# A change to a kernel

A Trainium2 kernel in raw Bass. Each change is traced through the code before it is run; then its result is given, and at the end why.

## The inputs

From the reference program:

~~~python
kernel_name = 'mk_gps_d1_gnn_r8_bff6d9'
~~~

The reference program's inputs, by name, type and shape:

~~~text
x: float32 [384, 1024]
src: int32 [12288]
dst: int32 [12288]
edge_type_5: int32 [12288]
L0_gnn_edge_type_weights: float32 [4]
L0_gnn_wq: float32 [1024, 1024]
L0_gnn_bq: float32 [1024]
L0_gnn_wk: float32 [1024, 1024]
L0_gnn_bk: float32 [1024]
L0_gnn_wv: float32 [1024, 1024]
L0_gnn_bv: float32 [1024]
L0_gnn_wiq: float32 [1024, 1024]
L0_gnn_biq: float32 [1024]
L0_gnn_wik: float32 [1024, 1024]
L0_gnn_bik: float32 [1024]
L0_gnn_wiv: float32 [1024, 1024]
L0_gnn_biv: float32 [1024]
L0_gnn_wo: float32 [1024, 1024]
L0_gnn_bo: float32 [1024]
L0_mix_Wq: float32 [1024, 1024]
L0_mix_bq: float32 [1024]
L0_mix_Wk: float32 [1024, 1024]
L0_mix_bk: float32 [1024]
L0_mix_Wv: float32 [1024, 1024]
L0_mix_bv: float32 [1024]
L0_mix_Wo: float32 [1024, 1024]
L0_mix_bo: float32 [1024]
L0_ffn_base_W: float32 [1024, 1024]
L0_ffn_base_b: float32 [1024]
L0_ffn_disc_mu: float32 [8, 1024]
L0_ffn_disc_sigma: float32 [8, 1024]
L0_ffn_down_W: float32 [8, 1024, 64]
L0_ffn_down_b: float32 [8, 64]
L0_ffn_up_W: float32 [8, 64, 1024]
L0_ffn_up_b: float32 [8, 1024]
L0_ffn_conv_W: float32 [8, 1024, 1024]
L0_ffn_conv_b: float32 [8, 1024]
~~~

## The kernel

This version passes the check below. Parts that the changes do not touch are left out, as marked.

~~~python
from contextlib import ExitStack
import concourse.bass as bass
from concourse import mybir
F32 = mybir.dt.float32
F32R = mybir.dt.float32r
I32 = mybir.dt.int32
U32 = mybir.dt.uint32
ALU = mybir.AluOpType
ACT = mybir.ActivationFunctionType
X = mybir.AxisListType.X
ds = bass.ds
P = 128
N = 384
D = 1024
NT = N // P
KB = D // P
HD = 64
HALF = 512
# ... lines 19 to 25 left out
EXPERTS = 8
R = 64
# ... lines 28 to 30 left out
SLOTS = 3
A_BASE = [4 * m for m in range(4)]
JOBS = 40
def slot_use(r):
    return r % SLOTS, (16, 16, 0)[r % SLOTS] + r // SLOTS
V2_JOBS = ((0, 1, 2, 3), (5, 6, 7, 8))
K2_FIRST = 4
# ... lines 38 to 54 stand in the diff
    with ExitStack() as ctx:
        def sb(name, shape, dt):
            return ctx.enter_context(nc.sbuf_tensor(name, shape, dt))
        def sem(name):
            return ctx.enter_context(nc.semaphore(name))
        key_dram = nc.dram_tensor("key_dram", [CH, P], F32, kind="Internal").ap()
        tables = [nc.dram_tensor(f"table{g}", [N * N, 1], F32, kind="Internal").ap() for g in range(STREAMS)]
        raw = [sb(f"raw{s}", [P, D], F32) for s in range(SLOTS)]
        w_hi = [sb(f"w_hi{s}", [P, D], F32R) for s in range(SLOTS)]
        w_lo = [sb(f"w_lo{s}", [P, D], F32R) for s in range(SLOTS)]
        xT = [sb(f"xT_{c}", [P, KB, N], F32R) for c in ("hi", "lo")]
        T0 = [sb(f"T0_{c}", [P, KB, N], F32R) for c in ("hi", "lo")]
        T1 = [sb(f"T1_{c}", [P, KB, N], F32R) for c in ("hi", "lo")]
        T2 = [sb(f"T2_{c}", [P, KB, N], F32R) for c in ("hi", "lo")]
        Q2 = sb("Q2", [P, KB, N], F32)
        V2 = sb("V2", [P, KB, N], F32)
        mask = sb("mask", [P, NT, N], F32)
        U = sb("U", [P, 6 * D], F32)
        x_rows = U[:, 0:NT * D].rearrange("p (t d) -> p t d", t=NT)
# ... lines 74 to 87 left out
        probT = [sb(f"probT_{c}", [P, NT, N], F32R) for c in ("hi", "lo")]
# ... lines 89 to 93 left out
        ones_f32 = cst[:, C_ONE:C_ONE + P]
# ... lines 95 to 109 left out
        where = sb("where", [P, CH], I32)
        stats = sb("stats", [P, NT, 2, 6], F32)
        mv = sb("mv", [P, NT, 2], F32)
        rstd = sb("rstd", [P, 4, NT], F32)
        smax = sb("smax", [P, 2, NT], F32)
# ... lines 115 to 122 stand in the diff
        conv_row = k2f[:, 0:D]
        raw_down = k2f[:, D:D + KB * R].rearrange("p (k r) -> p k r", k=KB)
        raw_up = k2f[:, D + 512:D + 512 + KB * R].rearrange("p (k r) -> p k r", k=KB)
        raw_upb = k2f[:, 2 * D:2 * D + KB]
        raw_downb = k2f[:, 2 * D + 8:2 * D + 9]
        h_low = k2f[:, 2 * D + 16:2 * D + 16 + N]
# ... lines 129 to 149 stand in the diff
        edges_in = sem("edges_in")
        x_in = [sem(f"x_in{t}") for t in range(NT)]
# ... lines 152 to 156 left out
        norm_step = sem("norm_step")
# ... lines 158 to 176 left out
        vs_ready = sem("vs_ready")
# ... lines 178 to 182 left out
        score_read = sem("score_read")
# ... lines 184 to 187 left out
        prob_turned = sem("prob_turned")
        pT_hi = sem("pT_hi")
        pT_ready = sem("pT_ready")
        pv_done = sem("pv_done")
# ... lines 192 to 194 left out
        ol_ready = sem("ol_ready")
# ... lines 196 to 199 left out
        feat_ready = sem("feat_ready")
# ... lines 201 to 204 left out
        ml_ready = sem("ml_ready")
        rows_in = sem("rows_in")
        xr_in = sem("xr_in")
        res_ready = sem("res_ready")
        c_done = sem("c_done")
        x2_ready = sem("x2_ready")
        x2n_ready = sem("x2n_ready")
        x2n_mid = sem("x2n_mid")
        x2_turned = sem("x2_turned")
        x2_hi = sem("x2_hi")
# ... lines 215 to 220 stand in the diff
        small_in = sem("small_in")
        convb_in = sem("convb_in")
# ... lines 223 to 226 left out
        aug_zero = sem("aug_zero")
# ... lines 228 to 231 left out
        hT_ready = sem("hT_ready")
        pc_hi = sem("pc_hi")
        pc_ready = sem("pc_ready")
# ... lines 235 to 239 left out
        def _(sp):
            def load_weights(slot, use, src):
                sp.wait_ge(lo_ready[slot], use + 1)
                sp.dma_start(raw[slot][:], src).then_inc(w_in[slot], 16)
            for t in range(NT):
                sp.dma_start(x_rows[:, t, :], x[t * P:(t + 1) * P, :]).then_inc(x_in[t], 16)
            for m in range(4):
                with sp.Fori(0, KB // 2) as i:
# ... lines 248 to 250 left out
                    for s in range(2):
                        sp.wait_ge(key_out, 16)
                        sp.wait_ge(xt_done, NT)
                        sp.wait_ge(where_ready, i * 2 + (8 * m + s + 1))
                        sp.dma_start(key_row[:, s, :],
                                     key_dram[ds(i * 2 * CJ + CJ * (8 * m + s), CJ), :]
                                     .rearrange("c e -> (c e)").partition_broadcast(P)
# ... lines 258 to 265 stand in the diff
            sp.dma_start(raw_up, upT[ds(expert, 1)].rearrange("a p k r -> (a p) k r")).then_inc(small_in, 16)
# ... lines 267 to 277 stand in the diff
                    sp.wait_ge(y_ready, half * NT + t + 1)
                    sp.dma_start(out[t * P:(t + 1) * P, c], x_rows[:, t, c]).then_inc(stored, 16)
            sp.wait_ge(stored, 16 * 2 * NT)
        @block.gpsimd
        def _(pool):
            def split_lo(slot, use):
# ... lines 284 to 290 stand in the diff
                pool.memset(tiny[:, n:n + 1], 0.0).then_inc(s, k)
            pool.memset(Q2[:, 0:2 * NT, :], ABSENT).then_inc(blanked, 1)
# ... lines 293 to 305 left out
            for g, into in enumerate([mask[:]] + later):
                pool.wait_ge(scattered[g], 16 * (DEEP + 1))
# ... lines 308 to 319 stand in the diff
                act.wait_ge(w_in[slot], use * 16 + 16)
                act.wait_ge(w_used[slot], use + 1)
                act.activation(w_hi[slot][:], raw[slot][:], ACT.Copy).then_inc(hi_ready[slot], 1)
            def guess_rstd(n):
                t = n % NT
                act.wait_ge(var_ready, n + 1)
# ... lines 326 to 340 stand in the diff
            act.dma_start(erow_i, edge_rows).then_inc(edges_in, 16)
            act.dma_start(ecol_i, edge_cols).then_inc(edges_in, 16)
            act.dma_start(bias[:], bias_cols).then_inc(const_in, 16)
            act.dma_start(disc_in[:], disc).then_inc(const_in, 16)
            norm_rows(0, xn_mid)
            split_hi(0, 0)
            for t in range(NT):
                act.wait_ge(xt_turned, t + 1)
                src, r = turned(t)
                act.activation(xT[0][:, :, r], src, ACT.Copy).then_inc(xt_hi, 1)
# ... lines 351 to 355 left out
            for m in range(4):
# ... lines 357 to 360 left out
                with act.Fori(0, KB // 2) as i:
                    for s in range(2):
                        split_hi(1 - s, A_BASE[m] + i + s)
                        act.wait_ge(w_used[s], A_BASE[m] + i + 2)
# ... lines 365 to 372 left out
            def v2_out(half):
                slot, use = slot_use(V2_JOBS[half][3])
# ... lines 375 to 378 left out
            def k2_hi(j, r):
                slot, use = slot_use(r)
# ... lines 381 to 396 left out
            def pair(j):
                rk, rq, rm, rv = pair_jobs(j)
                last = j == KB - 1
# ... lines 400 to 409 left out
                def square(dst, bank, n, r):
                    slot, use = slot_use(r)
                    act.wait_ge(w_used[slot], use + 2)
                    act.activation(dst, PS[:, bank, 0:N], ACT.Square,
                                   bias=bias[:, n * KB + j:n * KB + j + 1]).then_inc(sq_done, 1)
                if j:
                    act.wait_ge(pv_done, 2 * j)
                act.activation(vs[:, :, :, 0:HD],
                               v2_rows[:, :, j * P:(j + 1) * P].rearrange("p t (h d) -> p t h d", h=2),
                               ACT.Copy).then_inc(vh_ready, 1)
# ... lines 420 to 431 left out
                if j:
                    out_hi(j - 1)
                    act.wait_ge(feat_ready, j)
                square(sq_q, 1, 6, rq)
# ... lines 436 to 441 stand in the diff
                act.activation(sq_q, sq_q, ACT.Exp, scale=-0.5).then_inc(feat_exp, 1)
# ... lines 443 to 448 stand in the diff
                    act.wait_ge(ml_ready, j)
                act.activation(mix_v, PS[:, 1, 0:N], ACT.Identity,
                               bias=bias[:, 8 * KB + j:8 * KB + j + 1]).then_inc(mixv_ready, 1)
            def pv_copy(j, h):
                act.wait_ge(pv_done, j * 2 + (h + 1))
                rows_in_psum = slice(64 * (1 - h), 64 * (1 - h) + 64)
                act.activation(pv_low[64 * h:64 * h + 64, :], PS[rows_in_psum, 7, 0:N],
                               ACT.Copy).then_inc(pv_copied, 1)
            def mix_hi(j):
                act.wait_ge(mix_ready, j + 2)
                act.activation(T2[0][:, j, :], mix_v, ACT.Copy).then_inc(mh_ready, 1)
            def out_hi(j):
                act.wait_ge(o_summed, j * 2 + 3)
                act.activation(T0[0][:, j, :], attn_o, ACT.Copy).then_inc(oh_ready, 1)
            for j in range(KB):
                pair(j)
# ... lines 465 to 493 stand in the diff
            def step(ins):
# ... lines 495 to 504 stand in the diff
            def row_norm(which, t, done):
                v, y, z, m = (rstd[:, c, t:t + 1] for c in range(4))
                dve.wait_ge(rstd_guess, NT * which + t + 1)
                step(dve.reciprocal(y, y))
                step(dve.tensor_tensor(z, y, y, ALU.mult))
                step(dve.tensor_tensor(z, z, v, ALU.mult))
                step(dve.tensor_scalar(z, z, -0.5, 1.5, ALU.mult, ALU.add))
# ... lines 512 to 531 stand in the diff
            dve.wait_ge(prep, 1)
            dve.tensor_tensor(ew_t[:, 0:4], ew_t[:, 0:4], ew[:], ALU.min).then_inc(prep, 1)
            dve.tensor_scalar(ew_t[:, 4:8], ew[:], 0.0, None, ALU.max).then_inc(prep, 1)
            def split_weights(slot, use):
                dve.wait_ge(hi_ready[slot], use + 1)
                dve.tensor_tensor(w_lo[slot][:], raw[slot][:], w_hi[slot][:].bitcast(F32),
                                  ALU.subtract).then_inc(lo_ready[slot], 1)
# ... lines 539 to 542 left out
            dve.scalar_tensor_tensor(out=erow[:, 0:P], in0=erow[:, 0:P], scalar=float(N), in1=erow[:, P:2 * P],
                                     op0=ALU.mult, op1=ALU.add).then_inc(key_calc, 1)
            for t in range(NT):
                dve.wait_ge(xt_hi, t + 1)
                src, r = turned(t)
                dve.tensor_tensor(xT[1][:, :, r], src, xT[0][:, :, r].bitcast(F32),
                                  ALU.subtract).then_inc(xt_done, 1)
            split_weights(0, 0)
            dve.wait_ge(aprep, 2)
            dve.tensor_tensor(ew[:], ew_t[:, 0:4], ew_t[:, 4:8], ALU.add).then_inc(prep, 1)
# ... lines 553 to 555 left out
            dve.scalar_tensor_tensor(out=ekey[:], in0=src_c, scalar=float(N), in1=dst_c,
                                     op0=ALU.mult, op1=ALU.add).then_inc(prep, 1)
# ... lines 558 to 574 left out
            def two_jobs(m, i):
                dst = [T0, T1, T2, None][m]
                splits_before = 8 * m
                for s in range(2):
# ... lines 579 to 581 left out
                    for c in range(CJ):
                        if c:
                            dve.wait_ge(dup_ready, job * CJ + c)
                        dve.scalar_tensor_tensor(
                            out=key_junk, in0=key_row[:, s, c * P:(c + 1) * P],
                            scalar=ekey[:, ds(ch0 + c, 1)], in1=tri, op0=ALU.is_equal, op1=ALU.mult,
                            accum_out=dup[:, ds(ch0 + c, 1)]).then_inc(dup_ready, 1)
# ... lines 589 to 641 left out
            def pv_sum(j, h):
                r = slice(64 * h, 64 * h + 64)
                dve.wait_ge(pv_copied, j * 2 + (h + 1))
                dve.scalar_tensor_tensor(out=attn_o[r, :], in0=PS[r, 7, 0:N],
                                         scalar=bias[r, 5 * KB + j:5 * KB + j + 1], in1=pv_low[r, :],
                                         op0=ALU.add, op1=ALU.add).then_inc(o_summed, 1)
            def mix_lo(j):
                dve.wait_ge(mh_ready, j + 1)
                dve.tensor_tensor(T2[1][:, j, :], mix_v, T2[0][:, j, :].bitcast(F32),
                                  ALU.subtract).then_inc(ml_ready, 1)
            def out_lo(j):
                dve.wait_ge(oh_ready, j + 1)
                dve.tensor_tensor(T0[1][:, j, :], attn_o, T0[0][:, j, :].bitcast(F32),
                                  ALU.subtract).then_inc(ol_ready, 1)
            def pair(j):
                last = j == KB - 1
                ahead = [slot_use(9 + 4 * j + n) for n in range(1, 5)]
# ... lines 659 to 665 stand in the diff
                    dve.wait_ge(score_read, j * 6 + (3 * h + 4))
                    dve.tensor_scalar(nmax[:, h, :], smax[:, h, :], -SCALE, None, ALU.mult).then_inc(nmax_ready, 1)
# ... lines 668 to 674 left out
                def turned_lo(h):
                    for t in range(NT):
                        dve.wait_ge(pT_hi, j * 6 + (3 * h + t + 1))
                        dve.tensor_tensor(probT[1][:, t, :], PS[:, TURN_BANKS[h][t], 0:N],
                                          probT[0][:, t, :].bitcast(F32), ALU.subtract).then_inc(pT_ready, 1)
# ... lines 680 to 691 left out
                dve.tensor_tensor(vs[:, :, :, HD:P],
                                  v2_rows[:, :, j * P:(j + 1) * P].rearrange("p t (h d) -> p t h d", h=2),
                                  vs[:, :, :, 0:HD].bitcast(F32), ALU.subtract).then_inc(vs_ready, 1)
# ... lines 695 to 701 left out
                dve.tensor_tensor(sq_q, sq_q, sq_k, ALU.add).then_inc(sq_summed, 1)
# ... lines 703 to 705 left out
                dve.tensor_tensor(feat[1], sq_q, feat[0].bitcast(F32), ALU.subtract).then_inc(feat_ready, 1)
# ... lines 707 to 710 left out
            for j in range(KB):
                pair(j)
# ... lines 713 to 761 stand in the diff
                                         moments[:, 1, k:k + 1]).then_inc(moment_done, 1)
            ls = [0]
            def lstep(ins):
# ... lines 765 to 771 stand in the diff
            m1 = moments[:, 3:4, :].broadcast_to([P, EXPERTS, KB])
            lstep(dve.tensor_tensor(dterm[:, 3], dterm[:, 0], m2, ALU.mult))
            lstep(dve.tensor_tensor(dterm[:, 4], dterm[:, 1], m1, ALU.mult))
            lstep(dve.tensor_tensor(dterm[:, 3], dterm[:, 3], dterm[:, 4], ALU.add))
            lstep(dve.tensor_tensor(dterm[:, 3], dterm[:, 3], dterm[:, 2], ALU.add))
            lstep(dve.tensor_reduce(loss[:, 0, :], dterm[:, 3], X, ALU.add))
            dve.wait_ge(loss_sum, 1)
            lstep(dve.tensor_copy(loss[:, 1, :], PS[:, 7, 0:EXPERTS]))
            lstep(dve.tensor_reduce(loss[:, 2, 0:1], loss[:, 1, :], X, ALU.min))
            lstep(dve.tensor_scalar(loss[:, 3, :], loss[:, 1, :], loss[:, 2, 0:1], 100.0, ALU.is_gt, ALU.mult))
            lstep(dve.tensor_tensor(loss[:, 3, :], loss[:, 3, :], eidx, ALU.add))
# ... lines 783 to 791 stand in the diff
            dve.wait_ge(down_hi, 1)
            dve.tensor_tensor(wd[:, :, R:P], raw_down, wd[:, :, 0:R].bitcast(F32), ALU.subtract).then_inc(down_ready, 1)
            dve.wait_ge(aug_hi, 2)
# ... lines 795 to 824 stand in the diff
                    dve.wait_ge(y_done, half * NT + t + 1)
                    dve.tensor_tensor(x_rows[:, t, c], PS[:, E_BANKS[half][t], :], x_rows[:, t, c],
# ... lines 827 to 839 stand in the diff
                o = PS[:, bank, 0:N]
                pe.wait_ge(hi_ready[slot], use + 1)
                for k in range(KB):
                    wh = w_hi[slot][:, k * P:(k + 1) * P]
                    pe.matmul(o, wh, src[0][:, k, :], start=(k == 0), stop=False)
                    pe.matmul(o, wh, src[1][:, k, :], start=False, stop=False)
                pe.wait_ge(lo_ready[slot], use + 2)
                for k in range(KB):
                    wl = w_lo[slot][:, k * P:(k + 1) * P]
                    last = pe.matmul(o, wl, src[0][:, k, :], start=False, stop=(k == KB - 1))
                last.then_inc(w_used[slot], 1)
# ... lines 851 to 853 left out
            def row_block(slot, use, src, banks, kp, first, final=False):
                pe.wait_ge(hi_ready[slot], use + 1)
                for part in range(2):
                    for k2 in range(2):
                        for t in range(NT):
                            rows_of(banks[t], src, w_hi, part, slot, kp, k2, t,
                                    first and part == 0 and k2 == 0, False)
                pe.wait_ge(lo_ready[slot], use + 2)
                for k2 in range(2):
# ... lines 863 to 884 stand in the diff
            pe.wait_ge(xn_mid, 1)
            turn(1, xt_turned)
            pe.wait_ge(xn_ready, 2)
            turn(2, xt_turned)
            pe.wait_ge(xt_done, NT)
            for m in range(4):
                src = [xT, xT, xT, T0][m]
# ... lines 892 to 903 left out
            def scores(j):
                pe.wait_ge(ql_ready, j + 1)
                pe.wait_ge(kl_ready, j + 1)
                for t in range(NT):
# ... lines 908 to 911 left out
                    for n, (qc, kc) in enumerate(((0, 0), (1, 0), (0, 1))):
                        for h in range(2):
                            own = slice(64 * h, 64 * h + 64)
                            last = pe.matmul(PS[:, SCORE_BANKS[h][t], 0:N], q_part[qc][own, t * P:(t + 1) * P],
# ... lines 916 to 918 left out
            def turn_probs(j, h):
                pe.wait_ge(prob_ready, j * 6 + (3 * h + 3))
                for m in range(NT):
                    for t in range(NT):
                        last = pe.transpose(PS[:, TURN_BANKS[h][m], t * P:(t + 1) * P],
                                            prob[:, h, t, m * P:(m + 1) * P], ident)
                    last.then_inc(prob_turned, 1)
            def pv(j, h):
                pe.wait_ge(pT_ready, j * 6 + (3 * h + 3))
                pe.wait_ge(o_summed, j * 2 + (h + 1))
                for m in range(NT):
                    for part in range(2):
                        last = pe.matmul(PS[:, 7, 0:N], vs[:, m, h, :], probT[part][:, m, :],
# ... lines 932 to 939 left out
            for j in range(KB):
                rk, rq, rm, rv = pair_jobs(j)
# ... lines 942 to 950 left out
                pe.wait_ge(score_read, j * 6 + 7)
# ... lines 952 to 960 left out
                pe.wait_ge(vs_ready, j + 1)
                pv(j, 0)
                turn_probs(j, 1)
                if last_pair:
                    pe.wait_ge(mixv_ready, KB + 1)
                    pe.wait_ge(ml_ready, 2)
                    row_block(*C_USES[0], T2, [PS[:, b, :] for b in C_BANKS[0]], 0, True)
                else:
                    pe.wait_ge(sq_done, 2 * j + 1)
                    column_job(*slot_use(rv), xT, 1)
                pe.wait_ge(sq_done, 2 * j + 2)
                coefficients(j)
                pv(j, 1)
# ... lines 974 to 1012 stand in the diff
                for t in range(NT):
                    r = slice(t * P, (t + 1) * P)
                    o = PS[:, E_BANKS[half][t], :]
                    pe.matmul(o, hT[0][:, r], pc[0][:, c], start=False, stop=False)
                    pe.matmul(o, hT[1][:, r], pc[0][:, c], start=False, stop=False)
                    pe.matmul(o, hT[0][:, r], pc[1][:, c], start=False, stop=True).then_inc(y_done, 1)
            def x_down():
                pe.wait_ge(down_ready, 1)
                for k in range(KB):
                    for part in range(2):
# ... lines 1023 to 1039 stand in the diff
                for k2 in range(2):
                    for part in range(2):
                        pe.matmul(o, aug[part][:, 2 * kp + k2, :], w_hi[s][:, k2 * HALF:(k2 + 1) * HALF],
                                  start=(kp == 0 and k2 == 0 and part == 0), stop=False)
                pe.wait_ge(lo_ready[s], use + 2)
                for k2 in range(2):
# ... lines 1046 to 1051 stand in the diff
def halves(w):
    return w.reshape(4, 2, P, 2, HALF).transpose(3, 0, 2, 1, 4).reshape(8, P, D)
def kernel(**inputs):
# ... lines 1055 to 1058 left out
    first = [columns(a["gnn_" + n].T) for n in ("wq", "wk", "wv", "wiq")]
    v2, k2 = halves(a["gnn_wiv"].T), columns(a["gnn_wik"].T)
# ... lines 1061 to 1066 left out
    weights = np.concatenate(first + pairs + outs + [halves(a["ffn_base_W"].T)])
    conv = np.concatenate([halves(a["ffn_conv_W"][e].T) for e in range(EXPERTS)])
# ... lines 1069 to 1104 left out
~~~

## The check

Each version is built for the chip and then run in the instruction-level simulator with its race detector on. The run must end, and the outputs must be finite and agree with the reference within bounds. A version can fail by a data race, a semaphore race, a deadlock, NaN or inf, wrong values, a read of memory that it has not written, or a refusal by the build. The simulator fills memory that was never written with NaN and refuses most reads of bytes that still belong to an earlier tile.

## Change 1, to the kernel above

~~~diff
--- before.py
+++ after.py
@@ -38,17 +38,19 @@
 def pair_jobs(j):
     first = 9 + 4 * j
     return first, first + (j < KB - 1), first + 1 + (j < KB - 1), first + 2 + (j < KB - 1)
-TAIL = [slot_use(JOBS + b) for b in range(32)]
-E_AT = [16, 17, 18, 19, 20, 21, 22, 26]
-V_AT = [23, 24, 25, 27, 28, 29, 30, 31]
-DVE_SPLITS = (25, 28, 30, 31)
-C_USES, E_USES, V_USES = TAIL[:16], [TAIL[i] for i in E_AT], [TAIL[i] for i in V_AT]
+TAIL = [slot_use(JOBS + b) for b in range(23)]
+SPARE = 4
+C_USES = TAIL[:16]
+E_USES = [(SLOTS + n, 0) for n in range(SPARE)] + TAIL[16:20]
+V_USES = [(SLOTS + n, 1) for n in range(SPARE)] + TAIL[20:23] + [(SLOTS, 2)]
+POOL_V = (0, 2, 4, 6)
 SCORE_BANKS = ((2, 3, 4), (5, 6, 2))
 TURN_BANKS = ((2, 3, 4), (5, 6, 2))
 V2_BANKS = ((2, 3, 4), (5, 6, 7))
 C_BANKS = ((3, 4, 1), (0, 5, 2))
-E_BANKS = ((4, 5, 3), (0, 1, 2))
-LN_BANKS = (6, 0, 2)
+E_BANKS = ((3, 2, 6), (0, 4, 5))
+V_BANKS = (1, 7)
+LN_BANKS = ((6, 0, 2), (6, 4, 0))
 C_ID, C_TRI, C_ONES, C_EIDX, C_ONE, C_ALL = 0, 128, 256, 384, 392, 520
 def gps_layer(nc, x, out, weights, conv, down, upT, up_b, down_b, conv_b, disc, bias_cols,
               rows, edge_weights, edge_rows, edge_cols, consts):
@@ -115,8 +117,13 @@
         nmax = sb("nmax", [P, 2, NT], F32)
         ssum = sb("ssum", [P, 2, NT], F32)
         rsum = sb("rsum", [P, 2, NT], F32)
-        tiny = sb("tiny", [P, 24], F32)
+        tiny = sb("tiny", [P, 32], F32)
         PS = ctx.enter_context(nc.psum_tensor("PS", [P, 8, HALF], F32))
+        raw += [V2[:].rearrange("p k n -> p (k n)")[:, n * D:(n + 1) * D] for n in range(3)]
+        raw += [mask[:].rearrange("p t n -> p (t n)")[:, 0:D]]
+        for part, k_tile, p_tile in ((w_hi, T1[0], probT[0]), (w_lo, T1[1], probT[1])):
+            part += [k_tile[:].rearrange("p k n -> p (k n)")[:, n * D:(n + 1) * D] for n in range(3)]
+            part += [p_tile[:].rearrange("p t n -> p (t n)")[:, 0:D]]
         row_bo = Q2[:].rearrange("p k n -> p (k n)")[:, 0:3 * D].rearrange("p (r d) -> p r d", r=3)
         k2f = U[:, NT * D:2 * NT * D]
         blank = [Q2[:, g * NT:(g + 1) * NT, :] for g in range(2)]
@@ -129,21 +136,22 @@
         h_sum = k2f[:, 2 * D + 400:2 * D + 400 + N]
         xn_T = V2[:]
         sq_junk = k2f[:, 2 * D + 16:2 * D + 16 + N]
+        sq_junk_act = k2f[:, 2 * D + 400:2 * D + 400 + N]
         t0h = T0[0][:].rearrange("p k n -> p (k n)")
         t0l = T0[1][:].rearrange("p k n -> p (k n)")
         wd = t0h[:, 0:KB * P].rearrange("p (k m) -> p k m", k=KB)
         hT = [t0h[:, D:D + N], t0h[:, D + N:D + 2 * N]]
         aug = [t0l[:, c * D:(c + 1) * D].rearrange("p (k m) -> p k m", k=KB) for c in range(2)]
-        pc = [T1[c][:].rearrange("p k n -> p (k n)")[:, 0:D] for c in range(2)]
+        pc = [T2[c][:].rearrange("p k n -> p (k n)")[:, 0:D] for c in range(2)]
         disc_in = sb("disc_in", [P, 2, EXPERTS, KB], F32)
         dterm = sb("dterm", [P, 5, EXPERTS, KB], F32)
         moments = sb("moments", [P, 4, KB], F32)
         loss = sb("loss", [P, 5, EXPERTS], F32)
         pick_i = sb("pick_i", [P, 1], I32)
-        w_in = [sem(f"w_in{s}") for s in range(SLOTS)]
-        hi_ready = [sem(f"hi_ready{s}") for s in range(SLOTS)]
-        lo_ready = [sem(f"lo_ready{s}") for s in range(SLOTS)]
-        w_used = [sem(f"w_used{s}") for s in range(SLOTS)]
+        w_in = [sem(f"w_in{s}") for s in range(SLOTS + SPARE)]
+        hi_ready = [sem(f"hi_ready{s}") for s in range(SLOTS + SPARE)]
+        lo_ready = [sem(f"lo_ready{s}") for s in range(SLOTS + SPARE)]
+        w_used = [sem(f"w_used{s}") for s in range(SLOTS + SPARE)]
         cst_in = sem("cst_in")
         const_in = sem("const_in")
         ew_in = sem("ew_in")
@@ -215,6 +223,7 @@
         x2_done = sem("x2_done")
         x2_copied = sem("x2_copied")
         moment_done = sem("moment_done")
+        moment_sq = sem("moment_sq")
         loss_step = sem("loss_step")
         loss_sum = sem("loss_sum")
         idx_ready = sem("idx_ready")
@@ -258,8 +267,16 @@
                                      ).then_inc(key_in[s], 16)
             for r in range(JOBS):
                 load_weights(*slot_use(r), weights[32 + r])
-            for b, (s, use) in enumerate(C_USES + E_USES[:7]):
-                load_weights(s, use, weights[72 + b])
+            for b in range(16):
+                load_weights(*C_USES[b], weights[72 + b])
+                if b == 5:
+                    sp.wait_ge(vs_ready, KB)
+                if b == 7:
+                    sp.wait_ge(score_read, KB * 6 + 1)
+                if 5 <= b < 9:
+                    load_weights(*E_USES[(b - 5)], weights[72 + 16 + (b - 5)])
+            for e in range(4, 8):
+                load_weights(*E_USES[e], weights[72 + 16 + e])
             sp.wait_ge(idx_ready, 1)
             expert = sp.value_load(pick_i[0:1, 0:1], min_val=0, max_val=EXPERTS - 1)
             sp.dma_start(raw_down, down[ds(expert, 1)].rearrange("a p k r -> (a p) k r")).then_inc(small_in, 16)
@@ -267,11 +284,10 @@
             sp.dma_start(raw_upb, up_b[ds(expert, 1)].rearrange("a p k -> (a p) k")).then_inc(small_in, 16)
             sp.dma_start(raw_downb[0:R, :], down_b[ds(expert, 1)].rearrange("a r o -> (a r) o")).then_inc(small_in, 16)
             for b, (s, use) in enumerate(V_USES):
+                load_weights(s, use, conv[ds(expert * 8 + b, 1)].rearrange("a p n -> (a p) n"))
                 if b == 3:
                     sp.dma_start(conv_row, conv_b[ds(expert, 1)].rearrange("a d -> (a d)").partition_broadcast(P)
                                  ).then_inc(convb_in, 16)
-                    load_weights(*E_USES[7], weights[72 + 23])
-                load_weights(s, use, conv[ds(expert * 8 + b, 1)].rearrange("a p n -> (a p) n"))
             for half in range(2):
                 c = slice(half * HALF, (half + 1) * HALF)
                 for t in range(NT):
@@ -284,7 +300,8 @@
                 pool.wait_ge(hi_ready[slot], use + 1)
                 pool.tensor_tensor(w_lo[slot][:], raw[slot][:], w_hi[slot][:].bitcast(F32),
                                    ALU.subtract).then_inc(lo_ready[slot], 1)
-            given = [(lo_ready[s], 1) for s in range(SLOTS)] + [(w_used[s], 1) for s in range(SLOTS)] + [
+            given = [(lo_ready[s], 1) for s in range(SLOTS + SPARE)] + [
+                (w_used[s], 1) for s in range(SLOTS + SPARE)] + [
                 (where_ready, 2), (bank_free[0], 1), (bank_free[1], 1), (score_read, 1),
                 (mixv_ready, 1), (mix_ready, 1), (o_summed, 1)]
             for n, (s, k) in enumerate(given):
@@ -308,12 +325,20 @@
                 pool.dma_start(into, tables[g].rearrange("(t p n) o -> p t (n o)", t=NT, p=P)).then_inc(mask_in, 16)
             pool.wait_ge(ql_ready, KB)
             pool.dma_start(row_bo, rows.partition_broadcast(P)).then_inc(rows_in, 16)
-            pool.wait_ge(ol_ready, KB)
-            pool.wait_ge(ml_ready, KB)
+            pool.wait_ge(prob_turned, KB * 6)
+            pool.wait_ge(feat_ready, KB)
             pool.dma_start(x_rows, x.rearrange("(t p) d -> p t d", p=P)).then_inc(xr_in, 16)
-            for b in range(2, 32):
-                if b not in DVE_SPLITS:
-                    split_lo(*TAIL[b])
+            pool.wait_ge(w_used[C_USES[15][0]], C_USES[15][1] + 2)
+            pool.memset(t0l[:, 0:2 * D].bitcast(F32), 0.0).then_inc(aug_zero, 1)
+            pool.wait_ge(aug_zero, 1)
+            pool.memset(hT[0][R:P, :].bitcast(F32), 0.0).then_inc(aug_zero, 1)
+            pool.wait_ge(aug_zero, 2)
+            pool.memset(hT[1][R:P, :].bitcast(F32), 0.0).then_inc(aug_zero, 1)
+            pool.wait_ge(aug_zero, 3)
+            pool.memset(hT[0][R:R + 1, :].bitcast(F32), 1.0).then_inc(aug_zero, 1)
+            split_lo(*E_USES[7])
+            for b in POOL_V:
+                split_lo(*V_USES[b])
         @block.scalar
         def _(act):
             def split_hi(slot, use):
@@ -326,15 +351,13 @@
                 act.activation(rstd[:, 1, t:t + 1], rstd[:, 0, t:t + 1], ACT.Sqrt).then_inc(rstd_guess, 1)
             def norm_rows(which, done):
                 guess_rstd(NT * which)
-                if which:
-                    split_hi(*E_USES[1])
                 guess_rstd(NT * which + 1)
                 act.wait_ge(rstd_ready, NT * which + 2)
                 act.activation(xn_rows[:, 1, :], x_rows[:, 1, :], ACT.Identity, scale=rstd[:, 2, 1:2],
                                bias=rstd[:, 3, 1:2]).then_inc(done, 1)
                 guess_rstd(NT * which + 2)
-            def turned(t):
-                b = LN_BANKS[t]
+            def turned(t, which=0):
+                b = LN_BANKS[which][t]
                 return PS[:, b:b + 2, :].rearrange("p b (k n) -> p (b k) n", k=4), slice(t * P, (t + 1) * P)
             act.dma_start(ew[:], edge_weights.partition_broadcast(P)).then_inc(ew_in, 16)
             act.dma_start(cst[:], consts).then_inc(cst_in, 16)
@@ -436,6 +459,8 @@
                 turned_hi(0)
                 split_hi(*ahead[2])
                 square(sq_k, 0, 7, rm)
+                if last:
+                    mix_value(j, rv)
                 pv_copy(j, 0)
                 turned_hi(1)
                 act.wait_ge(sq_summed, j + 1)
@@ -443,6 +468,9 @@
                 act.wait_ge(feat_exp, j + 1)
                 act.activation(feat[0], sq_q, ACT.Copy).then_inc(feat_hi, 1)
                 split_hi(*ahead[3])
+                if not last:
+                    mix_value(j, rv)
+            def mix_value(j, rv):
                 slot, use = slot_use(rv)
                 act.wait_ge(w_used[slot], use + 2)
                 if j:
@@ -465,29 +493,57 @@
             pv_copy(KB - 1, 1)
             mix_hi(KB - 1)
             out_hi(KB - 1)
-            for b in range(2, 17):
-                split_hi(*TAIL[b])
-            norm_rows(1, x2n_mid)
-            for t in range(NT):
+            def x2_high(t):
                 act.wait_ge(x2_turned, t + 1)
-                src, r = turned(t)
-                act.activation(xT[0][:, :, r], src, ACT.Copy).then_inc(x2_hi, 1)
-            for t in range(NT):
+                banks, r = turned(t, 1)
+                act.activation(xT[0][:, :, r], banks, ACT.Copy).then_inc(x2_hi, 1)
+            def x2_copy(t):
                 act.wait_ge(x2_done, t + 1)
-                src, r = turned(t)
-                act.activation(xn_T[:, :, r], src, ACT.Copy).then_inc(x2_copied, 1)
-            for b in range(18, 30):
-                split_hi(*TAIL[b])
+                banks, r = turned(t, 1)
+                act.activation(xn_T[:, :, r], banks, ACT.Copy).then_inc(x2_copied, 1)
+            for b in range(2, 16):
+                split_hi(*C_USES[b])
+                if b == 2:
+                    act.wait_ge(pv_done, 2 * KB)
+                if 6 <= b < 10:
+                    split_hi(*E_USES[b - 6])
+                if b == 10:
+                    act.activation(tiny[:, 24:25], tiny[:, 0:1], ACT.Sqrt)
+            guess_rstd(NT)
+            guess_rstd(NT + 1)
+            x2_high(0)
+            guess_rstd(NT + 2)
+            x2_high(1)
+            split_hi(*E_USES[4])
+            for n in range(3):
+                act.wait_ge(lo_ready[SLOTS + n], 2)
+            x2_copy(0)
+            split_hi(*E_USES[5])
+            x2_copy(1)
+            split_hi(*E_USES[6])
+            x2_high(2)
+            x2_copy(2)
+            act.wait_ge(x2_copied, NT)
+            for k in range(3, KB):
+                if k > 3:
+                    act.wait_ge(moment_sq, k - 3)
+                act.activation(sq_junk_act, xn_T[:, k, :], ACT.Square,
+                               accum_out=moments[:, 1, k:k + 1]).then_inc(moment_sq, 1)
+            split_hi(*E_USES[7])
+            for b in range(5):
+                split_hi(*V_USES[b])
             act.wait_ge(hdown_done, 1)
             act.activation(h_low[0:R, :], PS[R:2 * R, 7, 0:N], ACT.Copy).then_inc(hlow_ready, 1)
+            split_hi(*V_USES[5])
             act.wait_ge(h_step, 2)
             act.activation(hT[0][0:R, :], h_sum[0:R, :], ACT.Copy).then_inc(hT_hi, 1)
-            split_hi(*TAIL[30])
-            act.wait_ge(w_used[V_USES[3][0]], V_USES[3][1] + 2)
-            act.activation(pc[0][:, 0:HALF], PS[:, 6, :], ACT.Copy).then_inc(pc_hi, 1)
-            split_hi(*TAIL[31])
-            act.wait_ge(w_used[V_USES[7][0]], V_USES[7][1] + 2)
-            act.activation(pc[0][:, HALF:D], PS[:, 7, :], ACT.Copy).then_inc(pc_hi, 1)
+            split_hi(*V_USES[6])
+            split_hi(*V_USES[7])
+            for half in range(2):
+                slot, use = V_USES[4 * half + 3]
+                act.wait_ge(w_used[slot], use + 2)
+                act.activation(pc[0][:, half * HALF:(half + 1) * HALF], PS[:, V_BANKS[half], :],
+                               ACT.Copy).then_inc(pc_hi, 1)
         @block.vector
         def _(dve):
             normed = [0]
@@ -495,10 +551,10 @@
                 normed[0] += 1
                 ins.then_inc(norm_step, 1)
                 dve.wait_ge(norm_step, normed[0])
-            def row_stats(which, t):
-                for c in range(2):
-                    dve.bn_stats(stats[:, t, c, :], x_rows[:, t, c * HALF:(c + 1) * HALF]).then_inc(norm_step, 1)
-                normed[0] += 2
+            def half_stats(t, c):
+                dve.bn_stats(stats[:, t, c, :], x_rows[:, t, c * HALF:(c + 1) * HALF]).then_inc(norm_step, 1)
+                normed[0] += 1
+            def row_stats(t):
                 dve.wait_ge(norm_step, normed[0])
                 step(dve.bn_aggr(mv[:, t, :], stats[:, t, :, :].rearrange("p c s -> p (c s)")))
                 dve.tensor_scalar(rstd[:, 0, t:t + 1], mv[:, t, 1:2], EPS, None, ALU.add).then_inc(var_ready, 1)
@@ -512,20 +568,26 @@
                 step(dve.tensor_tensor(z, z, y, ALU.mult))
                 dve.scalar_tensor_tensor(out=m, in0=mv[:, t, 0:1], scalar=-1.0, in1=z,
                                          op0=ALU.mult, op1=ALU.mult).then_inc(rstd_ready, 1)
-                if t != 1:
+                if which or t != 1:
                     dve.tensor_scalar(xn_rows[:, t, :], x_rows[:, t, :], mv[:, t, 0:1], z,
                                       ALU.subtract, ALU.mult).then_inc(done, 1)
-            def turned(t):
-                b = LN_BANKS[t]
+            def turned(t, which=0):
+                b = LN_BANKS[which][t]
                 return PS[:, b:b + 2, :].rearrange("p b (k n) -> p (b k) n", k=4), slice(t * P, (t + 1) * P)
             dve.wait_ge(x_in[0], 16)
-            row_stats(0, 0)
+            half_stats(0, 0)
+            half_stats(0, 1)
+            row_stats(0)
             dve.wait_ge(x_in[1], 16)
-            row_stats(0, 1)
+            half_stats(1, 0)
+            half_stats(1, 1)
+            row_stats(1)
             row_norm(0, 0, xn_ready)
             row_norm(0, 1, xn_ready)
             dve.wait_ge(x_in[2], 16)
-            row_stats(0, 2)
+            half_stats(2, 0)
+            half_stats(2, 1)
+            row_stats(2)
             row_norm(0, 2, xn_ready)
             dve.wait_ge(ew_in, 16)
             dve.tensor_scalar(ew_t[:, 0:4], ew[:], -1.0, None, ALU.mult).then_inc(prep, 1)
@@ -659,7 +721,7 @@
                 def softmax_in(h):
                     for t in range(NT):
                         dve.wait_ge(score_done, j * 6 + (2 * t + h + 1))
-                        dve.memset(tiny[:, 16 + 3 * h + t:17 + 3 * h + t], 0.0)
+                        dve.memset(tiny[:, 26 + 3 * h + t:27 + 3 * h + t], 0.0)
                         dve.tensor_tensor_reduce(prob[:, h, t, :], PS[:, SCORE_BANKS[h][t], 0:N], mask[:, t, :], 1.0,
                                                  3.0 * ABSENT, ALU.add, ALU.max,
                                                  smax[:, h, t:t + 1]).then_inc(score_read, 1)
@@ -713,49 +775,58 @@
             pv_sum(KB - 1, 1)
             mix_lo(KB - 1)
             out_lo(KB - 1)
-            dve.wait_ge(rows_in, 16)
-            dve.wait_ge(xr_in, 16)
-            for r in range(2):
+            def add_rows(r):
                 if r:
-                    dve.wait_ge(res_ready, NT)
+                    dve.wait_ge(res_ready, r * NT)
                 for t in range(NT):
                     dve.tensor_tensor(x_rows[:, t, :], x_rows[:, t, :], row_bo[:, r, :], ALU.add).then_inc(res_ready, 1)
-            dve.wait_ge(res_ready, 2 * NT)
             def add_sums(half, t):
                 c = slice(half * HALF, (half + 1) * HALF)
-                if t < NT - 1:
-                    dve.wait_ge(c_done, half * (NT - 1) + t + 1)
+                if half and t < NT - 1:
+                    dve.wait_ge(c_done, t + 1)
                 else:
                     slot, use = C_USES[8 * half + 7]
                     dve.wait_ge(w_used[slot], use + 2)
                 dve.tensor_tensor(x_rows[:, t, c], PS[:, C_BANKS[half][t], :], x_rows[:, t, c],
                                   ALU.add).then_inc(x2_ready, 1)
+            def x2_low(t):
+                dve.wait_ge(x2_hi, t + 1)
+                banks, r = turned(t, 1)
+                dve.tensor_tensor(xT[1][:, :, r], banks, xT[0][:, :, r].bitcast(F32),
+                                  ALU.subtract).then_inc(x2_done, 1)
+            for b in range(2, 16):
+                split_weights(*C_USES[b])
+                if b == 5:
+                    dve.wait_ge(rows_in, 16)
+                    dve.wait_ge(xr_in, 16)
+                    add_rows(0)
+                if b == 7:
+                    add_rows(1)
+                if 6 <= b < 10:
+                    split_weights(*E_USES[b - 6])
+                if b == 9:
+                    dve.wait_ge(res_ready, 2 * NT)
+                    for t in range(NT):
+                        add_sums(0, t)
+                    for t in range(NT):
+                        dve.wait_ge(x2_ready, t + 1)
+                        half_stats(t, 0)
             for t in range(NT):
-                add_sums(0, t)
-            for t in range(2):
                 add_sums(1, t)
                 dve.wait_ge(x2_ready, NT + t + 1)
-                row_stats(1, t)
-                if t == 0:
-                    row_norm(1, 0, x2n_ready)
-            add_sums(1, 2)
-            row_norm(1, 1, x2n_ready)
-            dve.wait_ge(x2_ready, 2 * NT)
-            row_stats(1, 2)
-            row_norm(1, 2, x2n_ready)
-            for t in range(NT):
-                dve.wait_ge(x2_hi, t + 1)
-                src, r = turned(t)
-                dve.tensor_tensor(xT[1][:, :, r], src, xT[0][:, :, r].bitcast(F32),
-                                  ALU.subtract).then_inc(x2_done, 1)
-            dve.memset(t0l[:, 0:2 * D].bitcast(F32), 0.0).then_inc(aug_zero, 1)
-            dve.memset(hT[0][R:P, :].bitcast(F32), 0.0)
-            dve.memset(hT[1][R:P, :].bitcast(F32), 0.0).then_inc(aug_zero, 1)
-            dve.wait_ge(aug_zero, 2)
-            dve.memset(hT[0][R:R + 1, :].bitcast(F32), 1.0).then_inc(aug_zero, 1)
+                half_stats(t, 1)
+                row_stats(t)
+                row_norm(1, t, x2n_ready)
+                if t:
+                    x2_low(t - 1)
+            split_weights(*E_USES[4])
+            split_weights(*E_USES[5])
+            add_rows(2)
+            x2_low(2)
+            split_weights(*E_USES[6])
             dve.wait_ge(x2_copied, NT)
             dve.tensor_reduce(moments[:, 0, :], xn_T, X, ALU.add).then_inc(moment_done, 1)
-            for k in range(KB):
+            for k in range(3):
                 if k:
                     dve.wait_ge(moment_done, k + 1)
                 dve.tensor_tensor_reduce(sq_junk, xn_T[:, k, :], xn_T[:, k, :], 1.0, 0.0, ALU.mult, ALU.add,
@@ -765,7 +836,8 @@
                 ls[0] += 1
                 ins.then_inc(loss_step, 1)
                 dve.wait_ge(loss_step, ls[0])
-            dve.wait_ge(moment_done, KB + 1)
+            dve.wait_ge(moment_done, 4)
+            dve.wait_ge(moment_sq, KB - 3)
             lstep(dve.tensor_scalar(moments[:, 2, :], moments[:, 1, :], 1.0 / N, None, ALU.mult))
             lstep(dve.tensor_scalar(moments[:, 3, :], moments[:, 0, :], -2.0 / N, None, ALU.mult))
             m2 = moments[:, 2:3, :].broadcast_to([P, EXPERTS, KB])
@@ -783,9 +855,8 @@
             lstep(dve.tensor_reduce(loss[:, 4, 0:1], loss[:, 3, :], X, ALU.min))
             lstep(dve.tensor_scalar(loss[:, 4, 0:1], loss[:, 4, 0:1], float(EXPERTS - 1), None, ALU.min))
             dve.tensor_copy(pick_i[:], loss[:, 4, 0:1]).then_inc(idx_ready, 1)
-            for t in range(NT):
-                dve.tensor_tensor(x_rows[:, t, :], x_rows[:, t, :], row_bo[:, 2, :], ALU.add).then_inc(res_ready, 1)
             dve.wait_ge(small_in, 64)
+            dve.wait_ge(aug_zero, 4)
             dve.tensor_copy(wd[:, :, 0:R], raw_down).then_inc(down_hi, 1)
             dve.tensor_copy(aug[0][:, :, 0:R], raw_up).then_inc(aug_hi, 1)
             dve.tensor_copy(aug[0][:, :, R:R + 1], raw_upb.unsqueeze(2)).then_inc(aug_hi, 1)
@@ -795,30 +866,27 @@
             dve.tensor_tensor(aug[1][:, :, 0:R], raw_up, aug[0][:, :, 0:R].bitcast(F32), ALU.subtract).then_inc(aug_ready, 1)
             dve.tensor_tensor(aug[1][:, :, R:R + 1], raw_upb.unsqueeze(2), aug[0][:, :, R:R + 1].bitcast(F32),
                               ALU.subtract).then_inc(aug_ready, 1)
-            def split_lo(b):
-                s, use = TAIL[b]
-                dve.wait_ge(hi_ready[s], use + 1)
-                dve.tensor_tensor(w_lo[s][:], raw[s][:], w_hi[s][:].bitcast(F32),
-                                  ALU.subtract).then_inc(lo_ready[s], 1)
-            split_lo(25)
+            def split_p(half):
+                c = slice(half * HALF, (half + 1) * HALF)
+                dve.wait_ge(pc_hi, half + 1)
+                dve.tensor_tensor(pc[1][:, c], PS[:, V_BANKS[half], :], pc[0][:, c].bitcast(F32),
+                                  ALU.subtract).then_inc(pc_ready, 1)
+            split_weights(*V_USES[1])
+            split_weights(*V_USES[3])
             dve.wait_ge(convb_in, 16)
             dve.wait_ge(res_ready, 3 * NT)
             for t in range(NT):
                 dve.tensor_tensor(x_rows[:, t, :], x_rows[:, t, :], conv_row, ALU.add).then_inc(res_ready, 1)
-            def split_p(half):
-                c = slice(half * HALF, (half + 1) * HALF)
-                dve.wait_ge(pc_hi, half + 1)
-                dve.tensor_tensor(pc[1][:, c], PS[:, 6 + half, :], pc[0][:, c].bitcast(F32), ALU.subtract).then_inc(pc_ready, 1)
-            split_lo(28)
             dve.wait_ge(hlow_ready, 1)
             dve.tensor_tensor(h_sum[0:R, :], PS[0:R, 7, 0:N], h_low[0:R, :], ALU.add).then_inc(h_step, 1)
             dve.wait_ge(h_step, 1)
             dve.tensor_scalar(h_sum[0:R, :], h_sum[0:R, :], raw_downb[0:R, :], 0.0, ALU.add, ALU.max).then_inc(h_step, 1)
+            split_weights(*V_USES[5])
             dve.wait_ge(hT_hi, 1)
             dve.tensor_tensor(hT[1][0:R, :], h_sum[0:R, :], hT[0][0:R, :].bitcast(F32), ALU.subtract).then_inc(hT_ready, 1)
-            split_lo(30)
+            split_weights(*V_USES[7])
             split_p(0)
-            split_lo(31)
+            split_p(1)
             def final_rows(half):
                 c = slice(half * HALF, (half + 1) * HALF)
                 for t in range(NT):
@@ -827,13 +895,12 @@
                                       ALU.add).then_inc(y_ready, 1)
             dve.wait_ge(res_ready, 4 * NT)
             final_rows(0)
-            split_p(1)
             final_rows(1)
         @block.tensor
         def _(pe):
-            def turn(t, turned):
+            def turn(t, turned, which=0):
                 for k in range(KB):
-                    last = pe.transpose(PS[:, LN_BANKS[t] + k // 4, (k % 4) * P:(k % 4 + 1) * P],
+                    last = pe.transpose(PS[:, LN_BANKS[which][t] + k // 4, (k % 4) * P:(k % 4 + 1) * P],
                                         xn_rows[:, t, k * P:(k + 1) * P], ident)
                 last.then_inc(turned, 1)
             def column_job(slot, use, src, bank):
@@ -863,22 +930,22 @@
                     for t in range(NT):
                         last = rows_of(banks[t], src, w_lo, 0, slot, kp, k2, t, False, final and k2 == 1)
                 last.then_inc(w_used[slot], 1)
-            def row_tile(bank, src, t, kp, slots, first, final):
+            def row_tile(bank, src, t, kp, uses, first, final):
                 lasts = []
-                for n, slot in enumerate(slots):
+                for n, (slot, use) in enumerate(uses):
+                    if t == 0:
+                        pe.wait_ge(hi_ready[slot], use + 1)
                     for k2 in range(2):
                         for part in range(2):
                             rows_of(bank, src, w_hi, part, slot, kp + n, k2, t,
                                     first and n == 0 and k2 == 0 and part == 0, False)
+                    if t == 0:
+                        pe.wait_ge(lo_ready[slot], use + 2)
                     for k2 in range(2):
                         last = rows_of(bank, src, w_lo, 0, slot, kp + n, k2, t, False,
-                                       final and n == 1 and k2 == 1)
+                                       final and n == len(uses) - 1 and k2 == 1)
                     lasts.append(last)
                 return lasts
-            def split_ready(slots_and_uses):
-                for slot, use in slots_and_uses:
-                    pe.wait_ge(hi_ready[slot], use + 1)
-                    pe.wait_ge(lo_ready[slot], use + 2)
             pe.wait_ge(cst_in, 16)
             pe.wait_ge(xn_ready, 1)
             turn(0, xt_turned)
@@ -974,39 +1041,37 @@
             for half in range(2):
                 banks = [PS[:, b, :] for b in C_BANKS[half]]
                 uses = C_USES[8 * half:8 * half + 8]
-                for b in range(half == 0, 6):
+                for b in range(half == 0, 5 if half else 8):
                     pe.wait_ge(ol_ready if b >= 4 else ml_ready, 2 * (b % 4) + 2)
-                    row_block(*uses[b], T2 if b < 4 else T0, banks, b % 4, b == 0)
-                split_ready(uses[6:8])
-                pe.wait_ge(ol_ready, KB)
-                slots = (uses[6][0], uses[7][0])
-                for t in range(NT):
-                    lasts = row_tile(banks[t], T0, t, 2, slots, False, True)
-                    if t < NT - 1:
-                        lasts[1].then_inc(c_done, 1)
-                for slot, last in zip(slots, lasts):
-                    last.then_inc(w_used[slot], 1)
-            pe.wait_ge(x2n_ready, 1)
-            turn(0, x2_turned)
-            pe.wait_ge(x2n_mid, 1)
-            turn(1, x2_turned)
+                    row_block(*uses[b], T2 if b < 4 else T0, banks, b % 4, b == 0, b == 7)
+            pe.wait_ge(ol_ready, KB)
+            for t in range(NT):
+                lasts = row_tile(banks[t], T0, t, 1, uses[5:8], False, True)
+                if t < NT - 1:
+                    lasts[2].then_inc(c_done, 1)
+                if t == 1:
+                    pe.wait_ge(x2n_ready, 1)
+                    turn(0, x2_turned, 1)
+            for (slot, use), last in zip(uses[5:8], lasts):
+                last.then_inc(w_used[slot], 1)
             pe.wait_ge(x2n_ready, 2)
-            turn(2, x2_turned)
-            split_ready(E_USES[0:2])
-            slots = (E_USES[0][0], E_USES[1][0])
+            turn(1, x2_turned, 1)
             for t in range(NT):
                 pe.wait_ge(x2_done, t + 1)
                 if t == NT - 1:
-                    pe.wait_ge(x2_copied, NT)
-                lasts = row_tile(PS[:, E_BANKS[0][t], :], xT, t, 0, slots, True, False)
-            for slot, last in zip(slots, lasts):
+                    pe.wait_ge(x2_copied, 1)
+                lasts = row_tile(PS[:, E_BANKS[0][t], :], xT, t, 0, E_USES[0:4], True, False)
+                if t == 0:
+                    pe.wait_ge(x2n_ready, 3)
+                    turn(2, x2_turned, 1)
+            for (slot, use), last in zip(E_USES[0:4], lasts):
                 last.then_inc(w_used[slot], 1)
-            for b in (2, 3):
-                row_block(*E_USES[b], xT, [PS[:, n, :] for n in E_BANKS[0]], b, False)
-            pe.wait_ge(loss_step, 7)
-            pe.matmul(PS[:, 7, 0:EXPERTS], ones_f32, loss[:, 0, :], start=True, stop=True).then_inc(loss_sum, 1)
-            for b in range(3):
+            pe.wait_ge(x2_copied, NT)
+            for b in range(4):
                 row_block(*E_USES[4 + b], xT, [PS[:, n, :] for n in E_BANKS[1]], b, b == 0)
+                if b == 0:
+                    pe.wait_ge(loss_step, 7)
+                    pe.matmul(PS[:, 7, 0:EXPERTS], ones_f32, loss[:, 0, :], start=True, stop=True).then_inc(loss_sum, 1)
             def y_sums(half):
                 c = slice(half * HALF, (half + 1) * HALF)
                 pe.wait_ge(pc_ready, half + 1)
@@ -1023,17 +1088,11 @@
                         last = pe.matmul(PS[:, 7, 0:N], wd[:, k, :], xT[part][:, k, :],
                                          start=(k == 0 and part == 0), stop=(k == KB - 1 and part == 1))
                 last.then_inc(hdown_done, 1)
+            x_down()
             pe.wait_ge(aug_ready, 2)
             for b, (s, use) in enumerate(V_USES):
                 half, kp = b // 4, b % 4
-                o = PS[:, 6 + half, :]
-                if b == 3:
-                    row_block(*E_USES[7], xT, [PS[:, n, :] for n in E_BANKS[1]], 3, False)
-                    x_down()
-                if b == 7:
-                    pe.wait_ge(hT_ready, 1)
-                    pe.wait_ge(aug_zero, 3)
-                    y_sums(0)
+                o = PS[:, V_BANKS[half], :]
                 if b == 4:
                     pe.wait_ge(h_step, 1)
                 pe.wait_ge(hi_ready[s], use + 1)
@@ -1046,6 +1105,8 @@
                     last = pe.matmul(o, aug[0][:, 2 * kp + k2, :], w_lo[s][:, k2 * HALF:(k2 + 1) * HALF],
                                      start=False, stop=(kp == 3 and k2 == 1))
                 last.then_inc(w_used[s], 1)
+            pe.wait_ge(hT_ready, 1)
+            y_sums(0)
             y_sums(1)
 def columns(w):
     return w.reshape(KB, P, KB, P).transpose(2, 1, 0, 3).reshape(KB, P, D)
~~~

### Trace

1. The diff, hunk by hunk.
- Constants: `TAIL` has 23 uses. `E_USES` is slots 3-6 at use 0 plus `TAIL[16:20]`. `V_USES` is slots 3-6 at use 1, `TAIL[20:23]`, then slot 3 at use 2. New `E_BANKS`, `V_BANKS`, `LN_BANKS[1]`.
- Allocation: `tiny` has 32 columns. Spare slots are views of `V2`, `mask`, `T1`, `probT`. `sq_junk_act` is new, `pc` moves to `T2`, 17 semaphores are added.
- SP: E0-E3 load early behind `vs_ready` and `score_read`; `conv_row` follows V3.
- Pool: 21 seeds, new waits for the `x_rows` reload, the `aug`/`hT` memsets, splits E7, V0, V2, V4, V6.
- ACT: `mix_value` runs earlier in the last pair; the tail is reordered; squares for k=3..7; one Sqrt on `tiny`.
- DVE: `half_stats`, `add_rows`, all C splits, `row_norm` writing every t in the second norm, moments k=0..2.
- PE: three- and four-slot `row_tile`, turns interleaved, `x_down` earlier, both `y_sums` last.

2. `tiny`: seeds fill columns 0-20, ACT writes 24, DVE writes 26-31. ACT reads column 0 after waits on `w_used[0]` that follow PE's wait on `lo_ready[0]`, which column 0's memset seeds.

3. Can the spare slots be overwritten while in use? SP loads E0 after `vs_ready >= 8`; the definition of `v2_rows` is left out. E3 lands in `mask` after `score_read >= 49`, which is 1 seed plus 48 reads. ACT writes `T1[0]` and `probT[0]` after `pv_done >= 16`, and DVE follows through `hi_ready`. `x2_copy` writes `V2` after `lo_ready[3..5] >= 2`. V0-V2 reload `V2` after `idx_ready`, which follows `moment_done >= 4` and `moment_sq >= 5`. Each printed reader is covered.

4. Slot numbers: C13, C14, C15 are r=53, 54, 55, slots 2, 0, 1, so `uses[5:8]` are distinct. E4-E7 are r=56-59, slots 2, 0, 1, 2. V4-V6 are slots 0, 1, 2. V7 needs `lo_ready[3] >= 3` (seed, E0, Pool's V0) and `w_used[3] >= 3` (seed, E0, V0). Each use has one hi split and one lo split.

5. The `x_rows` reload now waits for `prob_turned >= 48` and `feat_ready >= 8` instead of `ol_ready` and `ml_ready`. The aliases inside `U` are left out, so this step stays undecided.

6. PSUM banks in the tail.
- `turn(0, .., 1)` writes 6, 7 after `x2n_ready >= 1`, which follows `pv_sum(7, 1)`.
- `turn(1)` writes 4, 5 after `x2n_ready >= 2`, later than `add_sums(0,1)` and `add_sums(1,1)`.
- `turn(2)` writes 0, 1 after `x2n_ready >= 3`.
- E tile 0 takes bank 3 after `x2_done >= 1`. Tile 1 takes bank 2 after `x2_done >= 2`, issued after the waited `add_sums(1,2)`. Tile 2 takes bank 6 after `x2_copied >= 1`.
- Banks 0, 4, 5 and the loss in bank 7 follow `x2_copied >= 3`.
- `x_down` follows `down_ready`; V half 1 takes bank 7 after `h_step >= 1`.
- `x2_hi`, `x2_done`, `pc_hi` keep ACT and DVE apart on each turned bank.
No two engines meet in a bank.

7. Accumulation: half 0 ends with `final` at b=7 and is released by C7's `w_used`. Half 1 runs b=0..4 in blocks, then kp=1, 2, 3 in `row_tile`; `c_done` reaches 2 and t=2 uses C15's `w_used`, matching `add_sums`.

8. Is there a cycle in the tail? PE increments `c_done` to 2 before waiting for `x2n_ready >= 1`, so DVE reaches `var_ready` 4 and 5, and ACT passes `guess_rstd(3)` and `(4)`. `x2_high(0)` frees `x2_low(0)`; `var_ready` 6 needs C15, which PE finishes after `turn(0)`. `x2_high(2)` needs `turn(2)`, which needs E0-E3 and `x2n_ready >= 3`. ACT's squares precede `split_hi(E7)`, and PE runs E4 before waiting for `loss_step >= 7`. Of the `w_used` releases, ACT's V0-V4 need only those of the E blocks, and `x_down` does not depend on them. The early `mix_value` waits for `ml_ready >= 7`; the position of `mix_lo(6)` is left out. Every printed wait can be met.

9. Memsets on Pool follow C15's `w_used`, the last PE read of `T0`. The removed `pe.wait_ge(aug_zero, 3)` is replaced by `dve.wait_ge(aug_zero, 4)`, which precedes `aug_ready`, `h_step` and `hT_ready`. The operands are SBUF, legal for GpSimd. `pc` in `T2` is written long after C11.

10. Moments: `sq_junk` covers 2064-2447 and `sq_junk_act` 2448-2831 of `k2f`. Counts are 1+3=4 and 5. `h_sum` reuses the second range after DVE's `moment_sq` wait.

11. `res_ready` runs 3, 6, 9, 12, matching the waits. `add_rows(2)` has moved from behind the `lstep` chain, whose self-waits stood between it and the norm. It rewrites `x_rows[:, t, :]`, which `row_norm(1, t)` reads in `dve.tensor_scalar(xn_rows[:, t, :], x_rows[:, t, :], ...).then_inc(done, 1)`. Which wait covers each read?
- t=0: `x2_low(0)` waits for `x2_hi >= 1`, behind `x2_turned` 1 and `x2n_ready` 1.
- t=1: `x2_low(1)` waits for `x2_hi >= 2`, behind `x2n_ready` 2.
- t=2: the read increments `x2n_ready` to 3. DVE's next waits are `x2_hi >= 2`, `hi_ready` of E4 and E5, and `res_ready >= 6`. ACT reaches `split_hi(E5)` knowing `var_ready` 6, `x2_turned` 2, `x2_done` 1, and the releases of C13 and C14; none of these follows `x2n_ready` 3. `x2_low(2)`, whose wait would cover it, stands after `add_rows(2)`.
So no semaphore orders the read of `x_rows[:, 2, :]` before its rewrite.

12. Does the queue order them? The Trainium skill, "PSUM — Partial Sum Buffer", calls the VectorE queue strict FIFO, which is issue order. The Trainium skill, "VectorE: DVE Perf Modes", warns that the drain between DVE ops is no visibility fence. It measures only read-after-write, removed by one intervening op, and five stand between here. On completion order for a write after a read, the Trainium skill does not say. The pair remains without a wait on every schedule.

13. Weighing: banks, counts and waits close in steps 2-10, apart from three left-out places. The one open pair is step 11, in the tail and present on every schedule. Forecast: the race detector reports the DVE write-after-read on `x_rows[:, 2, :]`. If it accepts queue order for such a pair, the version passes, with the reload of step 5 as the remaining risk.

Verdict before the run: it fails with a data race (chance of passing: 40 in 100).

### Result

The version failed with a data race.

~~~text
RaceCondition: Serialization hazard (Pool instruction with Q7 core 0 writing SBUF partitions 64-79 then Pool instruction with Q7 core 4 writing SBUF partitions 64-79): the earlier instruction is Pool instruction #137 and engine Pool is only synchronized with Pool instructions through #136 when the current instruction issues; two Q7 cores both reading, or both writing, the same 16 SBUF partitions at the same time can corrupt data and hang the Pool engine (seen on trn2 hardware). Make the Pool engine wait for the earlier instruction's completion before it issues the current one.
Earlier instruction:
I-1020 :  PL Memset wait:S[aug_zero]>=3 out=[dt.float32@T0_hi_set+197632:[[3072, 1], [1, 384]]] mode=Const constant=1065353216  update:S[aug_zero]++1
Current instruction:
I-1022 :  PL TensorTensor wait:S[hi_ready2]>=20 out=[dt.float32r@w_lo2_set:[[1024, 128], [1, 1024]]] in=[dt.float32@raw2_set:[[1024, 128], [1, 1024]], dt.float32@w_hi2_set:[[1024, 128], [1, 1024]]] op=AluOpType.subtract  update:S[lo_ready2]++1
~~~

## Trying a fix

The message pairs two Pool writes of SBUF partitions 64-79. The earlier is `pool.memset(hT[0][R:R + 1, :].bitcast(F32), 1.0)`: it starts at partition 64, so Q7 core 0 serves it. The current one is `split_lo(*E_USES[7])`: `TAIL[19]` is r=59, slot 2, use 19, hence `hi_ready2` >= 20. Its operands start at partition 0, so core 4 serves 64-79. The change moved the memsets to Pool and waited for `aug_zero` 1, 2 and 3 between them, but not for the fourth increment; Pool is synchronized only through #136. The repair has to make Pool wait for memset #137 before the split. `pool.wait_ge(aug_zero, 4)` there suffices, since `aug_zero` has four increments. The three earlier changes of start partition have their waits, and all later splits start at partition 0.

~~~diff
--- before.py
+++ after.py
@@ -337,4 +337,5 @@
             pool.wait_ge(aug_zero, 3)
             pool.memset(hT[0][R:R + 1, :].bitcast(F32), 1.0).then_inc(aug_zero, 1)
+            pool.wait_ge(aug_zero, 4)
             split_lo(*E_USES[7])
             for b in POOL_V:
~~~

Pool issues the split only after the fourth memset has completed. The memset needs nothing that comes later, so no cycle arises, and no count changes. `add_rows(2)` precedes `x2_low(2)`, which leads through `x2_copied` and ACT's squares to `hi_ready2` 20, so the pair of step 11 had already run without a report. What remains is the run after E7: V splits, conv loads, `pc` and the final sums, whose printed waits close. A pass is likely. Chance of passing: 88 in 100.

The patched version passed the check.

The run confirms that the Pool pair is ordered and that the step 11 pair draws no report; the patched version was not run on a chip. The patch cures the fault and gives up only an overlap: the split of E7 can no longer start beside the last memset. "The three earlier changes of start partition" is false: the memsets start at partitions 0, 64, 64 and 64, so one change lies among them; three waits separate the four.

## Why change 1 failed

The rule that decides the case: a Pool compute instruction's Q7 cores are counted from its operand's start partition, so two instructions with different starts can put two cores on the same 16 partitions, even of different tensors. The message shows such a pair: core 0 for the memset that starts at partition 64 and core 4 for the split that starts at partition 0, both writing partitions 64-79. It warns that two cores both reading, or both writing, the same 16 partitions at the same time can corrupt data and hang the Pool engine, as seen on trn2. The Trainium skill, "GPSIMD Engine Reference", adds that consecutive Pool instructions are no barrier between cores. In the kernel before the change these memsets ran on VectorE, so the pair did not exist.

The trace in hindsight. The right outcome was forecast from a wrong cause. Step 13 forecast "the race detector reports the DVE write-after-read on `x_rows[:, 2, :]`"; the report is a Pool pair. Its "one open pair" is false: the Pool pair was open too. Its claim that the waits close in steps 2-10 apart from left-out places is false as well, since the printed Pool code of step 9 lacked this wait. Its fallback, that the version passes if the detector accepts queue order for the step 11 pair, is false for the same reason. Step 9 closed the memsets on operand legality and `dve.wait_ge(aug_zero, 4)` without looking at the next Pool instruction. Step 11's pair stands unchanged in the patched version and draws no report there; that settles nothing about the chip. Step 12's "five stand between" is right: `x2_low(1)`, two `split_weights`, and `add_rows(2)` at t=0 and t=1. Steps 3, 5 and 8 rested on left-out lines; the pass clears them for the simulator.

To carry over. When compute instructions move onto GpSimd, compare their operands' start partitions with those of the Pool instructions before and after them. Where different starts let two different cores both read, or both write, the same 16 partitions, even of different tensors, Pool has to be ordered behind the earlier instruction's completion before it issues the later one. Where both operands start at the same partition, this hazard does not arise, because the same core serves the same partitions. A wait by another engine alone does not order the Q7 cores.
